# A change to a kernel

A Trainium2 kernel in raw Bass. Each change is traced through the code before it is run; then its result is given, and at the end why.

## The inputs

From the reference program:

~~~python
kernel_name = 'mk_xattn_ffn_d4_seqx_r4_e9e46a'
~~~

The reference program's inputs, by name, type and shape:

~~~text
x: float32 [16, 112, 256]
ctx_1024: float32 [16, 375, 256]
mask_BxS_ik0: int32 [16, 112]
mask_1xSxS2_ff0: float32 [1, 112, 375]
L0_xattn_wq: float32 [256, 256]
L0_xattn_wk: float32 [256, 256]
L0_xattn_wv: float32 [256, 256]
L0_xattn_wo: float32 [256, 256]
L0_xattn_bq: float32 [256]
L0_xattn_bk: float32 [256]
L0_xattn_bv: float32 [256]
L0_xattn_bo: float32 [256]
L0_ffn_Wg: float32 [256, 8]
L0_ffn_W1: float32 [8, 256, 1024]
L0_ffn_b1: float32 [8, 1024]
L0_ffn_W2: float32 [8, 1024, 256]
L0_ffn_b2: float32 [8, 256]
L1_xattn_kernel_q: float32 [1, 1, 256, 256]
L1_xattn_kernel_k: float32 [1, 1, 256, 256]
L1_xattn_kernel_v: float32 [1, 1, 256, 256]
L1_xattn_bias_q: float32 [256]
L1_xattn_bias_k: float32 [256]
L1_xattn_bias_v: float32 [256]
L1_ffn_ln1_g: float32 [256]
L1_ffn_ln1_b: float32 [256]
L1_ffn_Wqkv: float32 [256, 768]
L1_ffn_Wproj: float32 [256, 256]
L1_ffn_ln2_g: float32 [256]
L1_ffn_ln2_b: float32 [256]
L1_ffn_Wgate: float32 [256, 8]
L1_ffn_W1: float32 [8, 256, 1024]
L1_ffn_b1: float32 [8, 1024]
L1_ffn_W2: float32 [8, 1024, 256]
L1_ffn_b2: float32 [8, 256]
L2_xattn_Wq: float32 [256, 1024]
L2_xattn_Wk: float32 [256, 1024]
L2_xattn_Wv: float32 [256, 1024]
L2_xattn_Wo: float32 [1024, 256]
L2_ffn_w_gate: float32 [256, 8]
L2_ffn_b_gate: float32 [8]
L2_ffn_W1: float32 [8, 256, 1024]
L2_ffn_b1: float32 [8, 1024]
L2_ffn_W2: float32 [8, 1024, 256]
L2_ffn_b2: float32 [8, 256]
L3_xattn_W_Query: float32 [256, 1024]
L3_xattn_W_Key: float32 [256, 1024]
L3_xattn_W_Value: float32 [256, 1024]
L3_xattn_W_Output: float32 [1024, 256]
L3_xattn_B_Query: float32 [1024]
L3_xattn_B_Key: float32 [1024]
L3_xattn_B_Value: float32 [1024]
L3_xattn_B_Output: float32 [256]
L3_ffn_router_w: float32 [16, 256]
L3_ffn_router_bias: float32 [16]
L3_ffn_up_proj: float32 [16, 256, 128]
L3_ffn_gate_proj: float32 [16, 256, 128]
L3_ffn_down_proj: float32 [16, 128, 256]
L3_ffn_sh_gate: float32 [256, 256]
L3_ffn_sh_up: float32 [256, 256]
L3_ffn_sh_down: float32 [256, 256]
~~~

## The kernel

This version passes the check below. Parts that the changes do not touch are left out, as marked.

~~~python
from contextlib import ExitStack
import concourse.bass as bass
from concourse import mybir
F32 = mybir.dt.float32
I32 = mybir.dt.int32
U32 = mybir.dt.uint32
BF16 = mybir.dt.bfloat16
F32R = mybir.dt.float32r
ALU = mybir.AluOpType
ACT = mybir.ActivationFunctionType
AX = mybir.AxisListType.X
B, T, D = 16, 112, 256
S, SJ, J = 375, 125, 3
# ... lines 14 to 32 left out
        self.par = k % 2
# ... lines 34 to 38 left out
class Core:
    def __init__(self, nc, ctx):
        self.nc, self.ctx, self.counters = nc, ctx, {}
        self.held, self.times_held = {}, 0
        self.bank = [ctx.enter_context(nc.psum_tensor(f"bank{i}", [P, HALF], F32)) for i in range(8)]
    def keep(self, name, shape, dt=F32):
        return self.ctx.enter_context(self.nc.sbuf_tensor(name, shape, dt))
# ... lines 46 to 81 left out
def cross_attention(nc, core, name, ctx_in, w, dh, mask=None):
# ... lines 83 to 108 left out
    with ctx:
# ... lines 110 to 146 left out
        if mask:
            steps = sb("steps", [T, B], I32)
# ... lines 149 to 221 left out
        with nc.Block() as block:
# ... lines 223 to 456 left out
            def _(dve):
                def x_of(b):
                    return core.x[:, bass.ds(b.n, 1), :].rearrange("t a d -> t (a d)")
                def normalise_start(b):
# ... lines 461 to 464 left out
                    dve.tensor_scalar(stats[:, 8:9], stats[:, 7:8], 1e-5, None, ALU.add).then_inc(var_ready.sem, 1)
# ... lines 466 to 472 left out
                def take(p, b, at):
# ... lines 474 to 476 left out
                    if p[0] == "K":
                        dve.wait_ge(k_high.sem, k_high.at(count(p, b)))
                        for i in range(2):
                            rows, other = slice(i * dh, (i + 1) * dh), slice((1 - i) * dh, (2 - i) * dh)
                            ins = dve.scalar_tensor_tensor(
                                out=keys_hl[b.par][other, 2 * m + i, :], in0=bank[rows, 0:SP],
                                scalar=bk[rows, m:m + 1] if biased else 0.0,
                                in1=keys_hl[b.par][rows, 2 * m + i, :].bitcast(F32), op0=ALU.add, op1=ALU.subtract)
# ... lines 485 to 487 left out
                    if p[0] == "Y":
                        xb = core.x[:, bass.ds(b.n, 1), m * YW:(m + 1) * YW].rearrange("t a d -> t (a d)")
                        ins = dve.tensor_tensor(xb, bank[0:T, 0:YW], xb, ALU.add)
                    elif EC > 2:
# ... lines 492 to 494 left out
                        if biased:
                            ins = dve.scalar_tensor_tensor(
                                out=dst, in0=src, scalar=scale,
                                in1=bq[:, cs[0]:cs[-1] + 1].unsqueeze(2).broadcast_to([P, len(cs), T]),
                                op0=ALU.mult, op1=ALU.add)
                        else:
                            ins = dve.tensor_scalar(dst, src, scale, None, ALU.mult)
                    else:
                        HC = P // dh
                        for c in range(EC):
                            ins = dve.scalar_tensor_tensor(
# ... lines 506 to 508 left out
                                op0=ALU.add, op1=ALU.mult)
# ... lines 510 to 635 left out
def normalise_start(dve, stats, src, var_ready):
# ... lines 637 to 640 left out
    dve.tensor_scalar(stats[:, 8:9], stats[:, 7:8], 1e-5, None, ALU.add).then_inc(var_ready.sem, 1)
# ... lines 642 to 647 left out
def route(nc, core, name, w, E, topk, how, tile):
# ... lines 649 to 656 left out
    with ctx:
# ... lines 658 to 663 left out
        logits, logits2, eq1, eq2, both, scratch = (sb(n, [T, B, E]) for n in
                                                    ("logits", "logits2", "eq1", "eq2", "both", "scratch"))
# ... lines 666 to 709 left out
        with nc.Block() as block:
# ... lines 711 to 767 left out
            def _(dve):
                v = dve
                v.wait_ge(weights.sem, weights.at(16 * len(loads)))
                def take_logits(b):
                    v.wait_ge(made_G.sem, made_G.at(b.n + 1))
                    dst = logits[:, bass.ds(b.n, 1), :].rearrange("t a e -> t (a e)")
                    if biased:
                        v.tensor_tensor(dst, psG[b.par][0:T, 0:E], bg[:, :], ALU.add).then_inc(taken_G.sem, 1)
                    else:
                        v.tensor_copy(dst, psG[b.par][0:T, 0:E]).then_inc(taken_G.sem, 1)
                def body(b):
# ... lines 779 to 783 left out
                    if affine:
# ... lines 785 to 787 left out
                        ins = v.tensor_tensor(n, n, shift[:, :], ALU.add)
# ... lines 789 to 809 left out
                if topk == 2:
                    v.scalar_tensor_tensor(out=logits2[:, :, :], in0=eq1[:, :, :], scalar=NEG, in1=logits[:, :, :],
                                           op0=ALU.mult, op1=ALU.add)
                    v.drain()
                    first_best(logits2, m2, i2, eq2)
                    v.tensor_tensor(both[:, :, :], eq1[:, :, :], eq2[:, :, :], ALU.add).then_inc(to_count.sem, 1)
# ... lines 816 to 822 left out
                v.tensor_reduce(total[:, :], scratch[:, :, :], AX, ALU.add)
# ... lines 824 to 830 left out
                if tile:
                    gate = core.gate
                    for k, eq in enumerate((eq1, eq2)[:topk]):
                        v.tensor_tensor(logits2[:, :, :], scratch[:, :, :], eq[:, :, :], ALU.mult)
                        v.drain()
                        v.tensor_reduce(m1[:, :], logits2[:, :, :], AX, ALU.add)
# ... lines 837 to 844 left out
                    v.tensor_tensor_scan(scan[:, :, :].rearrange(flat), keepgoing[:, :, :].rearrange(flat),
                                         sums_eb[:, :, :].rearrange(flat), 0.0, ALU.mult, ALU.add)
                    v.drain()
                    if how != "cap":
                        v.tensor_tensor(over[:, :, :], scan[:, :, B - 1:B].broadcast_to([T, E, M]), steps[:, :, :], ALU.is_gt)
                        v.drain()
                        v.tensor_reduce(ntiles[:, :], over[:, :, :], AX, ALU.add)
                        v.drain()
                        v.tensor_tensor_scan(ends[:, :], core.ones[0:T, 0:E], ntiles[:, :], 0.0, ALU.mult, ALU.add)
# ... lines 854 to 861 left out
                        v.tensor_reduce(eidf[:, :], tiles_cmp[:, :, :], AX, ALU.add)
# ... lines 863 to 865 left out
                        v.tensor_copy(core.eid[0:1, 0:NT], eidf[:, :])
                    v.tensor_tensor(base[:, :, :], scan[:, :, :], sums_eb[:, :, :], ALU.subtract)
                    v.drain()
                    v.tensor_tensor(both[:, :, :], pos[0:T, 0:BE].rearrange("t (b e) -> t b e", e=E),
                                    base[:, :, :].rearrange("t e b -> t b e"), ALU.add)
                    v.drain()
                    for k, eq in enumerate((eq1, eq2)[:topk]):
# ... lines 873 to 875 left out
                        v.tensor_reduce(m1[:, :], scratch[:, :, :], AX, ALU.add)
                        v.tensor_reduce(m2[:, :], logits2[:, :, :], AX, ALU.add)
                        v.drain()
                        v.tensor_tensor(place[:, :], m1[:, :], m2[:, :], ALU.add)
                        v.drain()
                        v.tensor_scalar(place[:, :], place[:, :], -1.0, None, ALU.add)
                        v.drain()
                        if how == "cap":
# ... lines 884 to 892 left out
                            v.tensor_tensor(place[:, :], place[:, :], m2[:, :], ALU.add)
# ... lines 894 to 910 left out
def expert_tiles(nc, core, name, w, tile, NT, func, dynamic):
    CH = -(-tile // P)
    CW = tile // CH
    F = w["w1"].shape[3] // P
    ctx = ExitStack()
    with ctx:
# ... lines 917 to 919 left out
        w2 = [sb(f"w2_{i}", [P, F, D]) for i in range(2)]
        b1 = [sb(f"b1_{i}", [P, F]) for i in range(2)]
        b2 = [sb(f"b2_{i}", [CW, D]) for i in range(2)]
        xs = [sb(f"xs{i}", [CW, CH, D]) for i in range(2)]
        xT = sb("xT", [P, DC, tile])
        hidden = sb("hidden", [P, F, tile])
        ys = [sb(f"ys{i}", [CW, CH, D]) for i in range(2)]
        x_here = [core.counter(f"ctx_here{i}") for i in range(2)]
        w_here = [core.counter(f"w_here{i}") for i in range(2)]
        xT_made, xT_taken = core.counter("made_L"), core.counter("taken_L")
        h_made, h_taken = core.counter("made_H"), core.counter("taken_H")
        y_made, y_taken = core.counter("made_Y"), core.counter("taken_Y")
        stored = [core.counter(f"y_stored{i}") for i in range(2)]
        slots_in, slots_out = core.slots_in, core.slots_out
        psX, psH, psY = core.bank[0:2], core.bank[2:6], core.bank[6:8]
        eid = core.eid
        def rows(dram, t):
            return dram[bass.ds(t.n * tile, tile), :].rearrange("(c p) d -> p c d", p=CW)
        with nc.Block() as block:
            @block.sync
            def _(sp):
                def store(t):
                    sp.dma_start(rows(slots_out, t), ys[t.par][:, :, :]).then_inc(stored[t.par].sem, 16)
                def load(t, wait):
                    if wait:
                        sp.wait_ge(xT_made.sem, xT_made.at(t.n - 1))
                    sp.dma_start(xs[t.par][:, :, :], rows(slots_in, t)).then_inc(x_here[t.par].sem, 16)
                    if dynamic:
                        e = sp.value_load(eid[0:1, bass.ds(t.n, 1)], min_val=0, max_val=w["w1"].shape[0] - 1)
                    else:
                        e = t.n
                    if wait:
                        sp.wait_ge(h_taken.sem, h_taken.at(F * (t.n - 1)))
                    sp.dma_start(w1[t.par][:, :, :], w["w1"][bass.ds(e, 1)].rearrange("a p k f -> p (a k) f"))\
                        .then_inc(w_here[t.par].sem, 16)
                    sp.dma_start(b1[t.par][:, :], w["b1"][bass.ds(e, 1)].rearrange("a p f -> p (a f)"))\
                        .then_inc(w_here[t.par].sem, 16)
                    if wait:
                        sp.wait_ge(y_taken.sem, y_taken.at(CH * (t.n - 1)))
                        store(t + -2)
                    sp.dma_start(w2[t.par][:, :, :], w["w2"][bass.ds(e, 1)].rearrange("a p f d -> p (a f) d"))\
                        .then_inc(w_here[t.par].sem, 16)
                    sp.dma_start(b2[t.par][:, :], w["b2"][bass.ds(e, 1)].rearrange("a d -> (a d)").partition_broadcast(CW))\
                        .then_inc(w_here[t.par].sem, 16)
                load(Batch(0, 0), False)
                load(Batch(0, 1), False)
                with sp.Fori(0, (NT - 2) // 2) as i:
                    load(Batch(i, 2), True)
                    load(Batch(i, 3), True)
                if NT % 2:
                    load(Batch(0, NT - 1), True)
                for t in (NT - 2, NT - 1):
                    sp.wait_ge(y_taken.sem, y_taken.at(CH * (t + 1)))
                    store(Batch(0, t))
                for i in range(2):
                    sp.wait_ge(stored[i].sem, stored[i].at(16 * ((NT + 1 - i) // 2)))
            def run(engine, body):
                n = (NT - 1) // 2
                with engine.Fori(0, n) as i:
                    body(Batch(i, 0), False)
                    body(Batch(i, 1), False)
                for t in range(2 * n, NT):
                    body(Batch(0, t), t == NT - 1)
            @block.tensor
            def _(pe):
                def turn(t):
                    pe.wait_ge(x_here[t.par].sem, x_here[t.par].at(16 * t.half + 16))
                    pe.wait_ge(xT_taken.sem, xT_taken.at(t.n))
                    for k in range(DC):
                        for c in range(CH):
                            ins = pe.transpose(psX[k][:, c * CW:(c + 1) * CW], xs[t.par][:, c, k * P:(k + 1) * P],
                                               core.ident[0:CW, 0:CW])
                    ins.then_inc(xT_made.sem, 1)
                def body(t, last):
                    pe.wait_ge(w_here[t.par].sem, w_here[t.par].at(64 * t.half + 64))
                    pe.wait_ge(xT_taken.sem, xT_taken.at(t.n + 1))
                    for f in range(F):
                        pe.wait_ge(h_taken.sem, h_taken.at(F * t.n + (f - 3)))
                        for k in range(DC):
                            ins = pe.matmul(psH[f % 4][:, 0:tile], w1[t.par][:, k, f * P:(f + 1) * P], xT[:, k, :],
                                            start=(k == 0), stop=(k == DC - 1))
                        ins.then_inc(h_made.sem, 1)
                    if not last:
                        turn(t + 1)
                    for c in range(CH):
                        pe.wait_ge(y_taken.sem, y_taken.at(CH * t.n + (c - 1)))
                        for f in range(F):
                            if c == 0:
                                pe.wait_ge(h_taken.sem, h_taken.at(F * t.n + (f + 1)))
                            ins = pe.matmul(psY[c % 2][0:CW, 0:D], hidden[:, f, c * CW:(c + 1) * CW], w2[t.par][:, f, :],
                                            start=(f == 0), stop=(f == F - 1))
                        ins.then_inc(y_made.sem, 1)
                turn(Batch(0, 0))
                run(pe, body)
            @block.scalar
            def _(act):
                act.preload_act_table(func)
                def take_xT(t):
                    act.wait_ge(xT_made.sem, xT_made.at(t.n + 1))
                    act.activation(xT[:, 0, :], psX[0][:, 0:tile], ACT.Copy)
                    act.activation(xT[:, 1, :], psX[1][:, 0:tile], ACT.Copy).then_inc(xT_taken.sem, 1)
                def body(t, last):
                    act.wait_ge(w_here[t.par].sem, w_here[t.par].at(64 * t.half + 64))
                    for f in range(F):
                        act.wait_ge(h_made.sem, h_made.at(F * t.n + (f + 1)))
                        act.activation(hidden[:, f, :], psH[f % 4][:, 0:tile], func, bias=b1[t.par][:, f:f + 1])\
                            .then_inc(h_taken.sem, 1)
                    if not last:
                        take_xT(t + 1)
                take_xT(Batch(0, 0))
                run(act, body)
            @block.vector
            def _(dve):
                def body(t, last):
                    dve.wait_ge(w_here[t.par].sem, w_here[t.par].at(64 * t.half + 64))
                    dve.wait_ge(stored[t.par].sem, stored[t.par].at(16 * t.half))
                    for c in range(CH):
                        dve.wait_ge(y_made.sem, y_made.at(CH * t.n + (c + 1)))
                        dve.tensor_tensor(ys[t.par][:, c, :], psY[c % 2][0:CW, 0:D], b2[t.par][:, :], ALU.add)\
                            .then_inc(y_taken.sem, 1)
                run(dve, body)
        for i in range(2):
            x_here[i].stage_over(16 * ((NT + 1 - i) // 2))
            w_here[i].stage_over(64 * ((NT + 1 - i) // 2))
            stored[i].stage_over(16 * ((NT + 1 - i) // 2))
        xT_made.stage_over(NT)
        xT_taken.stage_over(NT)
        h_made.stage_over(F * NT)
        h_taken.stage_over(F * NT)
        y_made.stage_over(CH * NT)
        y_taken.stage_over(CH * NT)
def combine(nc, core, name, topk, next_loads=()):
    R = 8
    with ExitStack() as ctx:
        got = [ctx.enter_context(nc.sbuf_tensor(f"{name}_got{r}", [T, topk, D], F32)) for r in range(R)]
        gathered = [core.counter(f"gathered{r}") for r in range(R)]
        added = core.counter("taken_Y")
        with nc.Block() as block:
            @block.sync
            def _(sp):
                for dst, src in next_loads:
                    sp.dma_start(dst, src).then_inc(core.counter("weights").sem, 16)
            @block.gpsimd
            def _(pool):
                for b in range(B):
                    if b >= R:
                        pool.wait_ge(added.sem, added.at(b - R + 1))
                    for k in range(topk):
                        pool.indirect_dma_start(
                            out=got[b % R][:, k, :], out_offset=None, in_=core.slots_out[:, :],
                            in_offset=bass.IndirectOffsetOnAxis(ap=core.slot_out[:, k, b:b + 1], axis=0))\
                            .then_inc(gathered[b % R].sem, 16)
            @block.vector
            def _(dve):
                for b in range(B):
                    dve.wait_ge(gathered[b % R].sem, gathered[b % R].at(16 * topk * (b // R + 1)))
                    for k in range(topk):
                        ins = dve.scalar_tensor_tensor(out=core.x[:, b, :], in0=got[b % R][:, k, :],
                                                       scalar=core.gate[:, k, b:b + 1], in1=core.x[:, b, :],
                                                       op0=ALU.mult, op1=ALU.add)
                        if k < topk - 1:
                            dve.drain()
                    ins.then_inc(added.sem, 1)
        for r in range(R):
            gathered[r].stage_over(16 * topk * (B // R))
        added.stage_over(B)
def dense_experts(nc, core, name, w, NE):
    GT, GB = 4 * T, 4
    NG = B // GB
    ctx = ExitStack()
    with ctx:
        def sb(n, shape, dt=F32):
            return ctx.enter_context(nc.sbuf_tensor(f"{name}_{n}", shape, dt))
        wu = [sb(f"wu{i}", [P, DC, P]) for i in range(2)]
        wg = [sb(f"wg{i}", [P, DC, P]) for i in range(2)]
        wd = [sb(f"wd{i}", [P, D]) for i in range(2)]
        silu = [sb(f"silu{i}", [P, GT]) for i in range(2)]
        hidden = [sb(f"hidden{i}", [P, GT]) for i in range(2)]
        comb = [sb(f"comb{i}", [T, B]) for i in range(2)]
        w_here = [core.counter(f"w_here{i}") for i in range(2)]
        g_made, g_taken = core.counter("made_G"), core.counter("taken_G")
        u_made, u_taken = core.counter("made_H"), core.counter("taken_H")
        y_made, y_taken = core.counter("made_Y"), core.counter("taken_Y")
        psG, psU, psY = core.bank[0:2], core.bank[2:4], core.bank[4:8]
        with nc.Block() as block:
            @block.sync
            def _(sp):
                def load(e, wait):
                    if wait:
                        sp.wait_ge(y_made.sem, y_made.at(B * (e.n - 1)))
                    for dst, src in ((wg, "wg"), (wu, "wu")):
                        sp.dma_start(dst[e.par][:, :, :], w[src][bass.ds(e.n, 1)].rearrange("a p k f -> p (a k) f"))\
                            .then_inc(w_here[e.par].sem, 16)
                    sp.dma_start(wd[e.par][:, :], w["wd"][bass.ds(e.n, 1)].rearrange("a p d -> p (a d)"))\
                        .then_inc(w_here[e.par].sem, 16)
                load(Batch(0, 0), False)
                load(Batch(0, 1), False)
                with sp.Fori(0, (NE - 2) // 2) as i:
                    load(Batch(i, 2), True)
                    load(Batch(i, 3), True)
            @block.tensor
            def _(pe):
# ... lines 1122 to 1136 left out
                def down(e, g):
                    pe.wait_ge(u_taken.sem, u_taken.at(NG * e.n + (g + 1)))
                    for c in range(GB):
                        pe.wait_ge(y_taken.sem, y_taken.at(B * e.n + (GB * g + c - 3)))
                        pe.matmul(psY[c][0:T, 0:D], hidden[g % 2][:, c * T:(c + 1) * T], wd[e.par][:, :],
# ... lines 1142 to 1159 left out
            def _(dve):
                def mix(e, g):
                    dve.wait_ge(g_taken.sem, g_taken.at(NG * e.n + (g + 1)))
                    dve.wait_ge(u_made.sem, u_made.at(NG * e.n + (g + 1)))
                    dve.tensor_tensor(hidden[g % 2][:, :], silu[g % 2][:, :], psU[g % 2][:, 0:GT], ALU.mult)\
                        .then_inc(u_taken.sem, 1)
                def add(e, g):
                    for c in range(GB):
                        b = GB * g + c
                        dve.wait_ge(y_made.sem, y_made.at(B * e.n + (b + 1)))
                        dve.scalar_tensor_tensor(out=core.x[:, b, :], in0=psY[c][0:T, 0:D],
                                                 scalar=comb[e.par][:, b:b + 1], in1=core.x[:, b, :],
                                                 op0=ALU.mult, op1=ALU.add).then_inc(y_taken.sem, 1)
                def body(e):
# ... lines 1174 to 1176 left out
                    for g in range(NG):
                        mix(e, g)
                        if g:
                            add(e, g - 1)
                    add(e, NG - 1)
# ... lines 1182 to 1188 left out
def relu_attention(nc, core, name, ctx_in, w):
    scale = float(D) ** -0.5
    ctx = ExitStack()
    with ctx:
# ... lines 1193 to 1216 left out
        psL, psQ, psK, psV, psS, psY = (core.bank[0], core.bank[1], core.bank[2:4], core.bank[4:6], core.bank[6],
# ... lines 1218 to 1225 left out
        with nc.Block() as block:
# ... lines 1227 to 1247 left out
            def _(pe):
# ... lines 1249 to 1283 left out
                def heads(b, last):
# ... lines 1285 to 1301 left out
                    for j in range(J):
                        ins = pe.matmul(psY[0:T, 0:D], weightsT[:, j, :], v[b.par][:, j, :],
# ... lines 1304 to 1341 left out
            def _(dve):
# ... lines 1343 to 1350 left out
                def heads(b, last):
# ... lines 1352 to 1359 left out
                    dve.tensor_tensor(weightsT[:, :, :], weightsT[:, :, :], maskT[:, :, :], ALU.add)\
                        .then_inc(mixed.sem, 1)
                    dve.wait_ge(made["Y"].sem, made["Y"].at(b.n + 1))
                    dve.scalar_tensor_tensor(out=batch_row(core.x, b), in0=psY[0:T, 0:D], scalar=0.0,
                                             in1=batch_row(core.x, b), op0=ALU.max, op1=ALU.add)\
# ... lines 1365 to 1374 left out
def self_attention(nc, core, name, w):
    HG, G = 4, 4
    ctx = ExitStack()
    with ctx:
# ... lines 1379 to 1424 left out
        with nc.Block() as block:
# ... lines 1426 to 1610 left out
            def _(dve):
# ... lines 1612 to 1625 left out
                def rotate(b):
# ... lines 1627 to 1634 left out
                    dve.tensor_tensor(turned_q[:, :, :], turned_q[:, :, :], turned_by[:, :, :], ALU.add)\
# ... lines 1636 to 1639 left out
                    for c in range(DC):
                        ins = dve.tensor_tensor(keys[b.par][:, 8 * c:8 * c + 8, :],
                                                psR[:, (DC + c) * T:(DC + c + 1) * T].unsqueeze(1).broadcast_to([P, 8, T]),
                                                headmask[:, :].unsqueeze(2).broadcast_to([P, 8, T]), ALU.mult)
                    ins.then_inc(keys_ready.sem, 1)
                def group_max(b, g):
                    dve.wait_ge(scored.sem, scored.at(HG * b.n + (g + 1)))
                    dve.tensor_reduce(negmax[b.par][:, G * g:G * g + G],
                                      psS[g % 2][0:T, 0:G * T].rearrange("p (h t) -> p h t", t=T), AX, ALU.max,
                                      negate=True).then_inc(maxed.sem, 1)
                def divide(b):
                    dve.wait_ge(pv_done.sem, pv_done.at(HG * b.n + HG))
                    dve.reciprocal(inverse[:, :], sums[b.par][:, :])
                    dve.drain()
                    dve.tensor_tensor(o[:, :].rearrange("t (h e) -> t h e", e=16),
                                      psO[0:T, 0:D].rearrange("t (h e) -> t h e", e=16),
                                      inverse[:, :].unsqueeze(2).broadcast_to([T, H, 16]), ALU.mult)\
                        .then_inc(o_ready.sem, 1)
                def add(b):
                    dve.wait_ge(made["Y"].sem, made["Y"].at(b.n + 1))
                    y, x = batch_row(core.held["y"], b), batch_row(core.x, b)
                    dve.tensor_tensor(y, psR[0:T, 0:D], y, ALU.add).then_inc(taken["Y"].sem, 1)
                    dve.drain()
                    dve.tensor_tensor(x, x, y, ALU.add)
                def first():
                    b = Batch(0, 0)
                    norm_1(b)
                    norm_2(b)
                    norm_3(b)
                    norm_1(b + 1)
                    norm_2(b + 1)
                    dve.wait_ge(made["L"].sem, made["L"].at(1))
                    norm_3(b + 1)
                    rotate(b)
                    spread_keys(b)
                    rotate(b + 1)
                    group_max(b, 0)
                    group_max(b, 1)
                    norm_1(b + 2)
                    norm_2(b + 2)
                def heads(b, prior, after, after2, after3):
                    if prior:
                        divide(b + -1)
                    group_max(b, 2)
                    if after:
                        spread_keys(b + 1)
                    if after2:
                        norm_3(b + 2)
                    group_max(b, 3)
                    if after3:
                        norm_1(b + 3)
                    if after:
                        group_max(b + 1, 0)
                    if after2:
                        rotate(b + 2)
                    if after:
                        group_max(b + 1, 1)
                    if after3:
                        norm_2(b + 3)
                    if prior:
                        add(b + -1)
                run(dve, first, heads)
                divide(Batch(0, B - 1))
                add(Batch(0, B - 1))
        weights.stage_over(16 * len(loads))
        mask_ready.stage_over(1)
        for s in (var_ready, rstd_ready):
            s.stage_over(2 * B)
        for s in (normed_ready, o_ready, qk_made, rope_done, r_made, keys_ready, q_ready, *made.values(), *taken.values()):
            s.stage_over(B)
        for s in (scored, maxed, exped, turned, probsT_ready, pv_done):
            s.stage_over(HG * B)
def decoder(nc, a, out):
    with ExitStack() as ctx:
        core = Core(nc, ctx)
        core.start_sem = ctx.enter_context(nc.semaphore("start_sem"))
        core.x = core.keep("x", [T, B, D])
        core.ident = core.keep("ident", [P, P])
        core.ident_b = core.keep("ident_b", [P, P], BF16)
        core.neg_half = core.keep("neg_half", [P, 1])
# ... lines 1720 to 1726 stand in the diff
        core.slots_out = nc.dram_tensor("slots_out", [TILES["L0"] * TILE, D], F32, kind="Internal").ap()
        core.consts, core.tiles = a, TILES
        for n in SIGNALS:
            core.counter(n)
        known = set(core.counters)
        stages = STAGES(nc, core, a)
        for n, stage in enumerate(stages):
            if n < LAYERS:
# ... lines 1735 to 1741 stand in the diff
SIGNALS = (["start_loaded", "stored", "weights", "ctx_here0", "ctx_here1", "var_ready", "rstd_ready", "normed_ready",
            "scored", "maxed", "exped", "turned", "probsT_ready", "pv_done", "o_ready", "setup_done", "cums",
            "kept_copy", "scattered", "w_here0", "w_here1", "y_stored0", "y_stored1"]
           + [f"{m}_{c}" for m in ("made", "taken") for c in "LQKVOYGH"] + [f"gathered{r}" for r in range(8)]
           + ["qkv_made", "rope_done", "barred_ready", "w_split", "ctx_split", "k_high", "q_split"])
def STAGES(nc, core, a):
    l0 = {n: a["L0_" + n] for n in ("wq", "wk", "wv", "wo", "bq", "bk", "bv", "bo")}
    l2 = {n: a["L2_" + n] for n in ("wq", "wk", "wv", "wo")}
    l3 = {n: a["L3_" + n] for n in ("wq", "wk", "wv", "wo", "bq", "bk", "bv", "bo")}
    m = {n: a[n] for n in ("steps", "upto", "keys", "headmask")}
    f0 = {n: a["F0_" + n] for n in ("wg", "w1", "b1", "w2", "b2")}
    f1 = {n: a["F1_" + n] for n in ("wg", "w1", "b1", "w2", "b2", "g", "b")}
    f2 = {n: a["F2_" + n] for n in ("wg", "bg", "w1", "b1", "w2", "b2")}
    f3 = {"wg": a["F3_router"], "bg": a["F3_bg"]}
    d3 = {n: a["F3_" + n] for n in ("wg", "wu", "wd")}
    x1 = {n: a["X1_" + n] for n in ("wq", "wk", "wv", "bq", "bk", "bv", "maskT")}
    s1 = {n: a["S1_" + n] for n in ("g", "b", "wqkv", "wo", "cos", "sin", "causal")}
    s1["headmask"] = a["headmask"]
    def held(tensors, *steps):
        with ExitStack() as ctx:
            for n, shape in tensors.items():
                core.times_held += 1
                core.held[n] = ctx.enter_context(nc.sbuf_tensor(f"{n}_{core.times_held}", shape, F32))
            for step in steps:
                step()
    def sparse(name, w, topk, how, tile, function, several):
        return (lambda: held({"h_all": [T, B, D]}, lambda: route(nc, core, name, w, 8, topk, how, tile)),
                lambda: expert_tiles(nc, core, name + "t", w, tile, TILES[name], function, several))
    def combine_and_attend(name, topk, next_name, w):
        def steps():
            h = core.held
            combine(nc, core, name + "c", topk,
                    [(h["v0"][:, 0:DC, :], w["wk"]), (h["v1"][:, 0:DC, :], w["wv"]),
                     (h["wq"][:, :, :], w["wq"]), (h["wo"][:, :, :], w["wo"])])
            cross_attention(nc, core, next_name, a["ctxT"], w, 64)
        E = 64 * H
        held({"wq": [P, DC, E], "wo": [P, E // P, D], "v0": [P, J, E], "v1": [P, J, E]}, steps)
    def run_all(*steps):
        for step in steps:
            step()
    route_L1, tiles_L1 = sparse("L1", f1, 2, "cap", CAPACITY, ACT.Gelu, False)
    return [
        lambda: held({"zeros": [T, B, D]},
                     lambda: load_start(nc, core, a["x"], a["ident"]),
                     lambda: cross_attention(nc, core, "L0", a["ctxT"], l0, 16, m)),
        lambda: run_all(*sparse("L0", f0, 2, "pair", TILE, ACT.Relu, True),
                        lambda: combine(nc, core, "L0c", 2)),
        lambda: relu_attention(nc, core, "L1x", a["ctxT"], x1),
        lambda: run_all(lambda: held({"y": [T, B, D]}, lambda: self_attention(nc, core, "L1s", s1), route_L1),
                        tiles_L1, lambda: combine_and_attend("L1", 2, "L2", l2)),
        lambda: run_all(*sparse("L2", f2, 1, "all", TILE, ACT.Relu, True),
                        lambda: combine_and_attend("L2", 1, "L3", l3)),
        lambda: held({"hT_all": [P, DC, B * T], "comb": [T, B, 18]},
                     lambda: route(nc, core, "L3", f3, 16, 2, "dense", None),
                     lambda: dense_experts(nc, core, "L3d", d3, 18)),
    ]
def lay_out(inputs):
    import numpy as np
    def rows(w):
        w = np.asarray(w)
        return np.ascontiguousarray(w.reshape(w.shape[0] // P, P, w.shape[1]).transpose(1, 0, 2))
    def cols(v):
        return np.ascontiguousarray(np.asarray(v).reshape(-1, P).T)
    def row(v):
        return np.ascontiguousarray(np.asarray(v).reshape(1, -1))
    i = {k: np.asarray(v) for k, v in inputs.items()}
    a = {"x": np.ascontiguousarray(i["x"]), "ident": np.eye(P, dtype=np.float32)}
    a["ctxT"] = np.ascontiguousarray(i["ctx_1024"].reshape(B, S, DC, P).transpose(0, 3, 2, 1))
    a["steps"] = np.ascontiguousarray(i["mask_BxS_ik0"].T)
    a["upto"] = np.triu(np.ones((T, T), np.float32))
    a["keys"] = np.arange(S, dtype=np.float32)
    a["headmask"] = np.where(np.arange(P)[:, None] // 16 == np.arange(8)[None, :], 0.25, 0.0).astype(np.float32)
    for n in ("wq", "wk", "wv", "wo"):
        a["L0_" + n] = rows(i["L0_xattn_" + n].T)
    for n in ("bq", "bk", "bv"):
        a["L0_" + n] = cols(i["L0_xattn_" + n])
    a["L0_bo"] = row(i["L0_xattn_bo"])
    for n in ("wq", "wk", "wv", "wo"):
        a["L2_" + n] = rows(i["L2_xattn_W" + n[1]])
    for n, m in (("q", "Query"), ("k", "Key"), ("v", "Value"), ("o", "Output")):
# ... lines 1822 to 1826 left out
    for f, l, g in (("F0", "L0", "Wg"), ("F1", "L1", "Wgate"), ("F2", "L2", "w_gate")):
# ... lines 1828 to 1831 left out
        a[f + "_b2"] = np.ascontiguousarray(i[l + "b2"])
# ... lines 1833 to 1856 left out
    for n in ("L0", "L2"):
        a["steps_" + n] = np.tile(np.arange(-(-B * T // TILE), dtype=np.float32) * TILE, (8, 1))
# ... lines 1859 to 1873 left out
~~~

## The check

Each version is built for the chip and then run in the instruction-level simulator with its race detector on. The run must end, and the outputs must be finite and agree with the reference within bounds. A version can fail by a data race, a semaphore race, a deadlock, NaN or inf, wrong values, a read of memory that it has not written, or a refusal by the build. The simulator fills memory that was never written with NaN and refuses most reads of bytes that still belong to an earlier tile. The race detector takes semaphore waits and drains, with what follows from them, as order. Queue order serves between TensorE's matmuls and transposes, except in the row-tile case below; on another engine it does not order a compute instruction's write after an earlier compute instruction's read, whatever the distance. It also counts as data races, when nothing orders them, two engines on one PSUM bank and 32-partition quadrant, reads included; two matmuls from different row tiles of one tiling mode into one bank and quadrant; and two Pool instructions in which different Q7 cores both read or both write the same 16 partitions, the cores being counted from each operand's start partition. A wait on an engine's compute instruction covers its earlier compute instructions. Most reads of SBUF or PSUM bytes last written under another tensor's name are refused, padding included.

## Change 1, to the kernel above

~~~diff
--- before.py
+++ after.py
@@ -1720,7 +1720,7 @@
         core.ones = core.keep("ones", [P, P])
         core.gate = core.keep("gate", [T, 2, B])
         core.slot_in, core.slot_out = core.keep("slot_in", [T, 2, B], U32), core.keep("slot_out", [T, 2, B], U32)
-        core.eid = core.keep("eid", [1, 32], I32)
+        core.eid = core.keep("eid", [1, 40], I32)
         core.filled_sem = ctx.enter_context(nc.semaphore("filled_sem"))
         core.zeroed_sem = ctx.enter_context(nc.semaphore("zeroed_sem"))
         core.slots_in = nc.dram_tensor("slots_in", [4 * B * T, D], F32, kind="Internal").ap()
@@ -1735,7 +1735,7 @@
                 stage()
         store_end(nc, core, out)
         assert set(core.counters) == known, set(core.counters) - known
-TILE = 256
+TILE = 128
 CAPACITY = 2 * B * T // 8
 TILES = {"L0": (2 * B * T - 8) // TILE + 8, "L1": 8, "L2": (B * T - 8) // TILE + 8}
 BY_POOL_DMA = ["scattered"] + [f"gathered{r}" for r in range(8)]
~~~

### Trace

1. The diff, hunk by hunk.
   - Hunk 1: `core.eid` goes from `[1, 32]` to `[1, 40]` I32, 32 more bytes per partition.
   - Hunk 2: `TILE` goes from 256 to 128. This sets `TILES["L0"]`, `TILES["L2"]`, the rows of `slots_out`, the width of `steps_L0`/`steps_L2`, and `tile`, `CH`, `CW`, `NT` in `expert_tiles` for L0 and L2. L1 keeps `CAPACITY` = 448.

2. Sizes. With B*T = 1792, L0 has (3584-8)//128+8 = 27+8 = 35 tiles, where it had 13+8 = 21. L2 has 1784//128+8 = 13+8 = 21, where it had 14. `v.tensor_copy(core.eid[0:1, 0:NT], ...)` writes 35 entries for L0, and 40 hold them; the old 32 would not have. The `eid` growth is matched to its use.

3. DRAM rows. `slots_out` has 35*128 = 4480 rows. L0 stores 4480, L1 stores 8*448 = 3584, L2 stores 21*128 = 2688. `slots_in` has 4*1792 = 7168 rows, so every `rows(slots_in, t)` fits. No access leaves a tensor here.

4. Router shapes. `steps_*` becomes 8 by ceil(1792/128) = 14 values. The allocations of `over`, `steps`, `tiles_cmp` and part of the building of `eidf` stand in left-out lines, so nothing is concluded about them. The growth is on the order of 1 KiB, and the total cannot be formed.

5. `expert_tiles` at tile 128: CH = -(-128//128) = 1, CW = 128. The views `xs[CW, CH, D]`, `xT[P, DC, 128]`, `psX[k][:, 0:128]` and the transpose with `core.ident[0:128, 0:128]` are legal. Before, CH was 2 with CW 128, so only the chunk count changes.

6. Trip counts at NT = 35. SP loads tiles 0 and 1, then `Fori(0, 16)` loads 2..33, and the odd branch loads 34. `run` has n = 17 and covers 0..33, then tile 34 with `last`. At NT = 21: SP loop 9 trips covers 2..19, odd branch loads 20; `run` covers 0..19, then 20. Every load has a consumer.

7. SP reuse at CH = 1. `sp.wait_ge(y_taken.sem, y_taken.at(CH * (t.n - 1)))` waits for t-1 takes, so tile t-2 is added. `store(t + -2)` then reads a finished `ys`, and `w2`, `b2` of that parity are no longer read. For t = 2 the value is 1, tile 0; for t = 34 it is 33, tiles 0..32. The final stores wait for t+1. This closes for any CH.

8. `hidden` reuse: ACT writes `hidden[:, f, :]` for tile t+1 after `h_made` F*(t+1)+f+1, incremented by a PE instruction queued after tile t's Y matmuls. That wait covers PE's earlier instructions, so it is ordered.

9. The Y banks. PE writes `psY[c % 2][0:CW, 0:D]` after `pe.wait_ge(y_taken.sem, y_taken.at(CH * t.n + (c - 1)))`. Does this protect the bank at CH = 1? At CH = 2, chunk c = 0 of tile t waits for 2t-1 takes, and the previous use of `psY[0]` was chunk 2(t-1), take number 2t-1: exact. At CH = 1, c is always 0, so every tile uses `psY[0]`, bank 6. The previous use is tile t-1, which is take number t, but the wait asks for t-1.
   - t = 0: needs nothing.
   - t = 1: waits for 0, needs 1.
   - t = 17: waits for 16, needs 17.
   - t = 34: waits for 33, needs 34.

10. Could another wait supply the missing take? PE's Y matmul for tile t also waits `h_taken` (ACT, which waits only on `w_here`, `h_made` and `xT_made`), `w_here` of tile t (SP had waited for t-1 takes) and, in `turn(t + 1)`, `x_here` of tile t+1. That x load is issued after `xT_made.at(t)` but before load(t+1)'s `y_taken.at(t)` wait, so SP has still seen only t-1 takes. For t = 1 nothing on those paths involves DVE in this stage. DVE's `tensor_tensor` reading `psY[0]` for tile 0 is therefore unordered with PE's `start=True` matmul into the same bank and quadrants for tile 1.

11. Nature of the failure. The Trainium skill's PSUM page says a TensorE write against a VectorE read in one bank and quadrant is a collision, and that semaphores must guard it by bank. F matmuls per tile may leave DVE time enough in practice, but the detector counts waits, not timing. No hang arises, since the waits are weaker rather than stronger.

12. L1 with CH = 4 stays exact: chunk 0 of tile t waits 4t-1, while `psY[0]` was last used as take 4t-1.

13. Weighing: sizes, loops and stores close; the unseen router lines remain open. The missing take on `psY[0]` occurs in the L0 experts from tile 1 on, under every schedule, so the forecast is a data race on that bank between PE and DVE.

Verdict before the run: it fails with a data race (chance of passing: 5 in 100).

### Result

The version failed with a data race.

~~~text
PsumBankConflict: PSUM bank conflict (core 0): PE WRITE(bank6) and the earlier DVE READ(bank6) both use PSUM bank 6, partitions 0-31, and nothing orders them: the earlier instruction is DVE instruction #808 and engine PE is only synchronized with DVE instructions through #807.
Prior Instruction I-3595 : DVE TensorTensor wait:S[made_Y]>=R[DVE_tmp_3592] out=[dt.float32@L0t_ys0_set:[[256, 128], [1, 256]]] in=[dt.float32@bank6_set:[[512, 128], [1, 256]], dt.float32@L0t_b2_0_set:[[256, 128], [1, 256]]] op=AluOpType.add  update:S[taken_Y]++1
Current Instruction I-3387 :  PE Matmult wait:S[taken_H]>=R[PE_tmp_3353] out=[dt.float32@bank6_set:[[512, 128], [1, 256]]] in=[dt.float32@L0t_w2_1_set:[[2048, 128], [1, 256]], dt.float32@L0t_hidden_set:[[1024, 128], [1, 128]]] start_tensor_calc=True stop_tensor_calc=False tile_size=(128, 128) tile_position=(0, 0) 
~~~

## Trying a fix

Step 9 found this fault: PE's I-3387, reading `w2_1` and so an odd tile, overwrites bank6 unordered with DVE's #808, I-3595, reading an even tile from `ys0`'s side. A repair must align bank and wait; alternating banks by tile keeps the existing count exact, without a tighter wait.

~~~diff
--- before.py
+++ after.py
@@ -1007,5 +1007,5 @@
                             if c == 0:
                                 pe.wait_ge(h_taken.sem, h_taken.at(F * t.n + (f + 1)))
-                            ins = pe.matmul(psY[c % 2][0:CW, 0:D], hidden[:, f, c * CW:(c + 1) * CW], w2[t.par][:, f, :],
+                            ins = pe.matmul(psY[(CH * t.par + c) % 2][0:CW, 0:D], hidden[:, f, c * CW:(c + 1) * CW], w2[t.par][:, f, :],
                                             start=(f == 0), stop=(f == F - 1))
                         ins.then_inc(y_made.sem, 1)
@@ -1036,5 +1036,5 @@
                     for c in range(CH):
                         dve.wait_ge(y_made.sem, y_made.at(CH * t.n + (c + 1)))
-                        dve.tensor_tensor(ys[t.par][:, c, :], psY[c % 2][0:CW, 0:D], b2[t.par][:, :], ALU.add)\
+                        dve.tensor_tensor(ys[t.par][:, c, :], psY[(CH * t.par + c) % 2][0:CW, 0:D], b2[t.par][:, :], ALU.add)\
                             .then_inc(y_taken.sem, 1)
                 run(dve, body)
~~~

With CH = 1 tile t uses bank 6 + t % 2, last used by tile t-2, whose take is number t-1: exactly the count PE awaits. PE and DVE choose the same bank, and for L1's CH = 4 the index stays c % 2. No space or count changes. What remains is the left-out router code at 35 and 21 tiles, which the first fault may have hidden; that risk is modest. Chance of passing: 88 in 100.

The patched version passed the check.

The pass confirms that alternating banks by tile orders the Y writes behind the reads in the simulator; the patched version was not run on a chip. The patch cures the fault and gives up nothing of the change. PE's `y_taken` wait was another place to mend: one take more at CH = 1 would by the count also serve, by holding tile t's Y matmuls until DVE has taken tile t-1; that was not run. The `eid` hunk was not tested alone.

## Why change 1 failed

The Trainium skill's PSUM page decides the case: a TensorE write and a VectorE read on one bank and quadrant at once are a collision, and the read can return wrong data. Before the change, CH was 2 for L0 and L2, so chunk 0's wait for 2t-1 takes named exactly the last take of its bank. A chip is exposed as well; whether the accesses overlap there was not run.

The trace in hindsight. Step 9 decided it by counting takes per bank at CH = 1, and step 10 closed the other paths by which the missing take could have arrived. Both hold.

Step 4 left the router's unseen lines open. The result shows that the build took them and that the run reached the L0 experts. The pass of the patched version, with those lines unchanged, settles the rest for the simulator. The trace named no second fault, and none showed.

To carry over. When a tile size changes the number of chunks per tile, recount which bank each chunk uses and compare the wait's distance with the number of takes since that bank's last use, at the new count.
